# A change to a kernel

A Trainium2 kernel in raw Bass. Each change is traced through the code before it is run; then its result is given, and at the end why.

## The inputs

From the reference program:

~~~python
kernel_name = 'mk_conv_preact_d4_conv_nchw256_r4_dbd8c4'
~~~

The reference program's inputs, by name, type and shape:

~~~text
x: float32 [8, 64, 56, 56]
L0_conv_w1: float32 [12, 64]
L0_conv_b1: float32 [12]
L0_conv_w2: float32 [576, 12]
L0_conv_b2: float32 [576]
L0_conv_ws: float32 [9, 64]
L0_conv_bs: float32 [9]
L0_conv_fn_std: float32 [576]
L1_conv_Wq: float32 [8, 64]
L1_conv_bq: float32 [8]
L1_conv_Wk: float32 [8, 64]
L1_conv_bk: float32 [8]
L1_conv_Wv: float32 [64, 64]
L1_conv_bv: float32 [64]
L2_conv_weight: float32 [64, 64, 3, 3]
L2_conv_bias: float32 [64]
L3_conv_q_w: float32 [16, 64]
L3_conv_k_w: float32 [16, 64]
L3_conv_v_w: float32 [64, 64]
~~~

## The kernel

This version passes the check below. Parts that the changes do not touch are left out, as marked.

~~~python
from contextlib import ExitStack
import concourse.bass as bass
from concourse import mybir
F32 = mybir.dt.float32
F32R = mybir.dt.float32r
BF16 = mybir.dt.bfloat16
ALU = mybir.AluOpType
ACT = mybir.ActivationFunctionType
X = mybir.AxisListType.X
ds = bass.ds
B, C, H, W = 8, 64, 56, 56
P = 2 * C
GROUPS = B // 2
HW = H * W
ROWS = 8
CH = ROWS * W
NJ = HW // CH
PW = W + 2
PADDED = PW * (H + 2) + 4
TAPS = 9
MID = 12
# ... lines 22 to 25 left out
SP2 = 2 * PW
NSP = H // 2
PART = 2 * TAPS
SPREADS = 6
FIRST_KEYS = 3
PITCH = 32
QC = 128
NQ = -(-HW // QC)
KROWS = 6 * DK
SQ = 32
BLK = 128
HWQ = -(-HW // BLK) * BLK
FINISH_STEP = 3
TILES = NJ * NJ
GROUP_TILES = (NJ - 1) * TILES
PSLOTS = 5
# ... lines 42 to 59 stand in the diff
SUM_STEP = 14
ROW_LOADS = 4
ACT_BLOCKS = 3
ACT_TILES = ACT_BLOCKS * NJ
REST = ACT_BLOCKS * C
# ... lines 65 to 75 left out
def plan_banks():
    tiles, dens = {}, {}
    free = {4: (0.0, "nothing", 0), 5: (0.0, "nothing", 0), 7: (0.0, "nothing", 0)}
    def take(at, lasts, what, count):
        bank = min(free, key=lambda b: free[b][0])
        last = free[bank][1:]
# ... lines 82 to 85 left out
    for s in range(1, NJ):
        end = NQ * (s - 1) + SPLIT_STEP + 1
# ... lines 88 to 95 left out
    for k in range(NQ * (NJ - 1)):
        s, j = divmod(k, NQ)
        tiles[k] = []
        for n, (target, i) in enumerate(at.get(k, [])):
            reduced += 1
            if ORDER[i][0] < ACT_BLOCKS:
                summed += 1
                bank, last = take(k + 0.3 * n, 1.4, "summed", summed)
            else:
                bank, last = take(k + 0.3 * n, 0.9, "reduced", reduced)
            tiles[k].append((target, i, reduced, summed, bank, last))
        if j == FINISH_STEP - 1 and s:
            dens[s - 1] = take(k + 0.8, 1.5, "transposed", 2 * (s - 1) + 1)
    return tiles, dens
TILES_AT, DEN_BANK = plan_banks()
# ... lines 111 to 126 stand in the diff
    return max(j, 1) + 1
POOL_SUMS = pool_sums_upto(NQ - 1)
GROUP_SUMMED = (NJ - 1) * ACT_TILES
def build(nc, x, weights, vectors, cst, out):
    with ExitStack() as ctx:
        def sb(name, shape, dt=F32):
            return ctx.enter_context(nc.sbuf_tensor(name, shape, dt))
        def sem(name):
            return ctx.enter_context(nc.semaphore(name))
        xin = sb("xin", [P, HW])
        xw = sb("xw", [P, HW])
        xnp = sb("xnp", [P, PADDED])
# ... lines 139 to 144 left out
        cs = sb("cs", [P, CCOLS])
# ... lines 146 to 156 left out
        ve = sb("ve", [P, 1])
        rstd = sb("rstd", [P, 1])
# ... lines 159 to 164 stand in the diff
        cf = sb("cf", [P, TAPS])
        sf = sb("sf", [SP2, NSP * 2, TAPS])
        sf2 = sb("sf2", [SP2, NSP * 2, TAPS])
        sfs = sb("sfs", [SP2, 6, NSP * 2])
        wsm = sb("wsm", [P, 3])
        sfp = sb("sfp", [SP2, NSP, 3, PITCH], BF16)
# ... lines 171 to 176 left out
        VT = sb("VT", [QC, NQ, P])
# ... lines 178 to 202 left out
        PS = ctx.enter_context(nc.psum_tensor("PS", [P, 8, 512], F32))
        small = PS[:, 7, :]
        ACCB = 4
        OB = 6
        FB = 4
        SFB = 5
        front = PS[:, FB, :]
# ... lines 210 to 212 left out
        def pad_rows_at(t, off, n):
            return t[:, ds(off, n * PW)].rearrange("p (r w) -> p r w", w=PW)[:, :, 0:W]
        def rows(ap):
            return ap.rearrange("p (r w) -> p r w", w=W)
        def wcol(name):
            return wz[:, COLS[name][0]:COLS[name][1]]
        def v(name, n=P):
            return vec[0:n, VEC[name][0]:VEC[name][1]]
# ... lines 221 to 226 stand in the diff
        borders = sem("borders_zeroed")
        consts = sem("constants_ready")
# ... lines 229 to 231 left out
        x_loaded = sem("x_loaded")
# ... lines 233 to 241 left out
        xn_ready = [sem(f"xn_ready_{i}") for i in range(4)]
        mid_ready = sem("mid_ready")
        y1_ready = sem("y1_ready")
        y_ready = sem("y_ready")
# ... lines 246 to 284 left out
        mx_ready = sem("max_scores_ready")
        mx_free = sem("max_bank_free")
# ... lines 287 to 297 left out
        mx_summed = sem("max_scores_summed")
# ... lines 299 to 304 left out
        recip = sem("reciprocals_ready")
# ... lines 306 to 312 stand in the diff
            sp.dma_start(xin[:, :], x[0]).then_inc(x_loaded, 16)
            few, sel = COLS["conv"][0], CST["sel"][0]
            for dst, src in ((cs[:, 0:sel], cst[:, 0:sel]), (vec[:, :], vectors), (wz[:, 0:few], weights[:, 0:few])):
                sp.dma_start(dst, src).then_inc(w_loaded, 16)
            for dst, src in ((cs[:, sel:], cst[:, sel:]), (wz[:, few:], weights[:, few:])):
                sp.dma_start(dst, src).then_inc(taps_loaded, 16)
            sp.sem_inc(stored, 16)
            for loaded in (q_first, k_first, k_rest, q_rest):
                sp.sem_inc(loaded, 16)
            for first in (ocopy, d_ready, recip, fin_done):
                sp.sem_inc(first, 1)
# ... lines 324 to 330 left out
            def store(g):
                for s in range(NJ + 1):
                    if s:
                        c = slice((s - 1) * CH, s * CH)
                        sp.wait_ge(fin_done, NJ * g + s + 1)
                        sp.dma_start(out[g][:, c], xw[:, c]).then_inc(stored, 16)
                    if s < NJ - 1:
                        sp.wait_ge(mp_turned, (NJ - 1) * g + s + 1)
# ... lines 339 to 345 left out
            def group(g, last):
                sp.wait_ge(part_h, NJ * g + 1)
                spread(Qa, 0, 0, CH, q_first)
                sp.wait_ge(part_m, NJ * g + 1)
                spread(Qa, 1, 0, CH, q_first)
                sp.wait_ge(part_h, NJ * g + FIRST_KEYS)
                spread(Ka, 0, 0, FIRST_KEYS * CH, k_first)
                sp.wait_ge(part_l, NJ * g + 1)
                spread(Qa, 2, 0, CH, q_first)
                sp.wait_ge(part_m, NJ * g + FIRST_KEYS)
                spread(Ka, 1, 0, FIRST_KEYS * CH, k_first)
                sp.wait_ge(part_l, NJ * g + FIRST_KEYS)
                spread(Ka, 2, 0, FIRST_KEYS * CH, k_first)
                for part, ready in enumerate((part_h, part_m, part_l)):
                    sp.wait_ge(ready, NJ * g + NJ)
                    spread(Ka, part, FIRST_KEYS * CH, HW, k_rest)
                for part in range(3):
                    spread(Qa, part, CH, HW, q_rest)
# ... lines 364 to 370 stand in the diff
        def low_part(dve, g, j):
            c = slice(j * CH, (j + 1) * CH)
# ... lines 373 to 376 left out
        def _(dve):
            nc.vector.memset(xnp[:, :], 0.0).then_inc(borders, 1)
# ... lines 379 to 384 left out
            def centre_weights():
# ... lines 386 to 388 left out
                nc.vector.reduce_sum(wsm[:, 2:3], v("bs"), X).then_inc(consts, 1)
# ... lines 390 to 392 left out
                nc.vector.scalar_tensor_tensor(out=v("bs"), in0=wsm[:, 2:3].to_broadcast([P, TAPS]),
                                               scalar=-1.0 / TAPS, in1=v("bs"), op0=ALU.mult,
                                               op1=ALU.add).then_inc(consts, 1)
            def tap_constants():
                dve.wait_ge(taps_loaded, 2 * 16)
                nc.vector.tensor_copy(selb[:, :, :], cs[0:3 * PITCH, CST["sel"][0]:CST["sel"][1]]
                                      .rearrange("p (t c) -> p t c", t=TAPS))
                nc.vector.tensor_copy(identb[:, :], identf)
                nc.vector.tensor_scalar(tneg, wcol("conv"), -THRESHOLD, None, ALU.is_lt)
                nc.vector.tensor_scalar(wcol("conv"), wcol("conv"), THRESHOLD, None, ALU.is_gt).then_inc(ternary, 1)
                dve.wait_ge(ternary, 1)
                nc.vector.tensor_tensor(wt[:, :], wcol("conv"), tneg, ALU.subtract).then_inc(ternary, 1)
            n = [0]
            def link(g, ins):
                n[0] += 1
                ins.then_inc(dve_step, 1)
                dve.wait_ge(dve_step, LINKS * g + n[0])
            def chunk_stats(src, j):
                return nc.vector.bn_stats(st6[:, j, :], src[:, j * CH:(j + 1) * CH])
            def mean_var(g, layer, last):
                link(g, last)
                nc.vector.memset(idle[:, :], 0.0)
                nc.vector.bn_aggr(mv[:, :], st6[:, :, :].rearrange("p a b -> p (a b)")).then_inc(gn_mean[layer], 1)
            def squares(g, layer, bank):
                dve.wait_ge(gn_pm[layer], g + 1)
                link(g, nc.vector.tensor_tensor(dm[:, :], mv[:, 0:1], bank[:, 0:1], ALU.subtract))
                nc.vector.scalar_tensor_tensor(out=sq[:, :], in0=dm[:, :], scalar=dm[:, :], in1=mv[:, 1:2],
                                               op0=ALU.mult, op1=ALU.add).then_inc(gn_sq[layer], 1)
            def var_eps(g, layer, bank):
                dve.wait_ge(gn_pv[layer], g + 1)
                nc.vector.tensor_scalar(ve[:, :], bank[:, 1:2], 1e-5, None, ALU.add).then_inc(gn_ve[layer], 1)
            def bias(g, layer, bank):
                dve.wait_ge(gn_rstd[layer], g + 1)
                nc.vector.scalar_tensor_tensor(out=nb[:, :], in0=bank[:, 0:1], scalar=-1.0, in1=rstd[:, :],
                                               op0=ALU.mult, op1=ALU.mult).then_inc(gn_nb[layer], 1)
# ... lines 428 to 432 left out
            def front_stats(g):
                n[0] = 0
                dve.wait_ge(x_loaded, 16 * g + 16)
                for i in range(NJ - 1):
                    chunk_stats(xin, i)
                mean_var(g, 0, chunk_stats(xin, NJ - 1))
            def front_bias(g):
                bias(g, 0, front)
# ... lines 441 to 451 stand in the diff
                link(g, nc.vector.tensor_tensor(ysq[:, :], yf[:, :], yf[:, :], ALU.mult))
                link(g, nc.vector.reduce_sum(ys[:, 2:3], ysq[:, :], X))
                nc.vector.tensor_scalar(ys[:, 3:4], ys[:, 2:3], 1.0 / (TAPS - 1), None,
                                        ALU.mult).then_inc(yvar_ready, 1)
            def front_channel_filter(g):
                dve.wait_ge(ysd_ready, g + 1)
                link(g, nc.vector.tensor_scalar(ys[:, 5:6], ys[:, 4:5], 1e-10, None, ALU.add))
# ... lines 459 to 465 stand in the diff
                dve.wait_ge(sfT_ready, g + 1)
                link(g, nc.vector.tensor_tensor(
                    sf[:, :, :], PS[0:SP2, SFB, 0:2 * NSP * TAPS].rearrange("p (n t) -> p n t", t=TAPS),
                    v("bs", SP2).unsqueeze(1).to_broadcast([SP2, 2 * NSP, TAPS]), ALU.add))
                link(g, nc.vector.tensor_tensor(sf2[:, :, :], sf[:, :, :], sf[:, :, :], ALU.mult))
                nc.vector.reduce_sum(sfs[:, 2, :], sf2[:, :, :], X).then_inc(sfvar_ready, 1)
            def front_parts(g):
# ... lines 473 to 480 left out
                link(g, nc.vector.reciprocal(sfs[:, 3, :], sfs[:, 0, :]))
                link(g, nc.vector.scalar_tensor_tensor(out=sf[:, :, :], in0=sf[:, :, :], scalar=GAIN_OVER_K,
                                                       in1=per_pixel(3), op0=ALU.mult, op1=ALU.mult))
                sfv = sf[:, :, :].rearrange("p (n b) t -> p n (b t)", b=2)
                sf2v = sf2[:, :, :].rearrange("p (n b) t -> p n (b t)", b=2)
                link(g, nc.vector.tensor_copy(sfp[:, :, 0, 0:PART], sfv))
                link(g, nc.vector.tensor_tensor(sf2v, sfv, sfp[:, :, 0, 0:PART], ALU.subtract))
# ... lines 488 to 493 stand in the diff
                    k = NJ * g + j
                    dve.wait_ge(tap_ready, TAPS * k + t + 1)
                    if t % 2 == 0:
                        dve.wait_ge(tap_added, PE_TAPS * k + t // 2 + 1)
                    elif t < 7:
# ... lines 499 to 501 left out
                    nc.vector.scalar_tensor_tensor(
                        out=rows(prod[:, t, :]), in0=rows(PS[:, t % TAP_BANKS, 0:CH]), scalar=cf[:, t:t + 1],
                        in1=pad_rows_at(xnp, j * (ROWS * PW) + (t // 3) * PW + t % 3, ROWS),
                        op0=ALU.mult, op1=ALU.mult).then_inc(prod_ready, 1)
                def l0_sum(j, odd):
# ... lines 507 to 509 left out
                    nc.vector.tensor_tensor(xw[:, ds(j * CH, CH)], PS[:, ACCB + odd, 0:CH], pu[:, 2, :],
# ... lines 511 to 517 stand in the diff
                            if t == 4:
                                l0_sum(j - 1, 1 - odd)
                            tap(j, t)
                dve.wait_ge(l0_done, NJ * (g + 1) + 1)
                for i in range(NJ - 2):
                    chunk_stats(xw, i)
# ... lines 524 to 527 left out
                nc.vector.tensor_tensor(pooled[:, 1:2], dm[:, :], rstd[:, :], ALU.mult).then_inc(pooled_ready, 1)
                dve.wait_ge(km_ps, g + 1)
                link(g, nc.vector.tensor_tensor(km[:, 0:1], small[0:2 * CR, 20:21], v("bk", 2 * CR), ALU.add))
                nc.vector.tensor_tensor(km[:, 1:2], km[:, 0:1], v("bq", 2 * CR), ALU.mult).then_inc(km_ready, 1)
                dve.wait_ge(u_ps, g + 1)
                link(g, nc.vector.tensor_copy(uc[:, :], small[:, 21:23]))
                nc.vector.tensor_scalar(U[:, :], halfm, uc[:, 0:1], None, ALU.mult).then_inc(U_ready, 1)
# ... lines 535 to 537 left out
                for j in range(NJ):
# ... lines 539 to 541 left out
                    nc.vector.scalar_tensor_tensor(out=gated[:, j % 2, :], in0=PS[:, j % 3, 0:CH], scalar=v("bv"),
                                                   in1=att[:, j % 2, :], op0=ALU.add,
                                                   op1=ALU.mult).then_inc(gated_ready, 1)
# ... lines 545 to 548 left out
                for j in range(NJ):
                    dve.wait_ge(xn_ready[2], NJ * g + j + 1)
# ... lines 551 to 553 left out
                for j in range(NJ):
                    c = slice(j * CH, (j + 1) * CH)
                    dve.wait_ge(conv_ready, NJ * g + j + 1)
                    nc.vector.scalar_tensor_tensor(out=xw[:, c], in0=PS[:, j, 0:CH], scalar=v("bc"), in1=xw[:, c],
                                                   op0=ALU.add, op1=ALU.add).then_inc(l2_done, 1)
# ... lines 559 to 571 left out
                def max_tile(target, i, n, bank):
                    b, t = ORDER[i]
                    dve.wait_ge(mx_ready, GROUP_TILES * g + n)
                    nc.vector.reduce_max(nmt[:, target % 2, b, t:t + 1], PS[0:BLK, bank, 0:CH], X,
                                         negate=True).then_inc(mx_free, 1)
# ... lines 577 to 582 left out
                def split_high(target):
# ... lines 584 to 586 left out
                    nc.vector.tensor_reduce(mpv[:, 0, :], peaks, X, ALU.min).then_inc(mxstep, 1)
# ... lines 588 to 593 left out
                def split_low(sidx):
                    dve.wait_ge(mxstep, 2 * sidx + 2)
                    with nc.allow_low_precision(reason="bfloat16 parts of a float32 maximum, which add up to it"):
                        nc.vector.reduce_sum(mpv[:, 2, :], nm[:, :, :], X).then_inc(negm, 1)
# ... lines 598 to 602 left out
                def column_sums(sidx):
                    dve.wait_ge(dstep, sidx + 1)
                    nc.vector.reduce_sum(dcol[:, :], sme[:, :, :], X).then_inc(dcol_ready, 1)
                def turn_denominators(sidx, bank):
                    dve.wait_ge(d_ready, sidx + 2)
                    dve.wait_ge(fin_done, sidx + 1)
                    nc.vector.transpose(Rr[:, :], PS[:, bank, 0:CH]).then_inc(rstep, 1)
# ... lines 610 to 612 left out
                def turn_back(sidx):
                    dve.wait_ge(rstep, 2 * sidx + 2)
# ... lines 615 to 638 stand in the diff
                        if j == FINISH_STEP and s:
                            invert(sidx - 1)
                        if j == FINISH_STEP + 1 and s:
                            turn_back(sidx - 1)
                        if j == SPLIT_STEP + 1 and s < NJ - 1:
                            split_middle(sidx + 1)
                    for j in range(NQ):
# ... lines 646 to 656 left out
                        if j == SPLIT_STEP and s < NJ - 1:
                            dve.wait_ge(mx_free, GROUP_TILES * g + TILES * (s + 1))
# ... lines 659 to 676 left out
            front_stats(0)
            centre_weights()
            squares(0, 0, front)
            var_eps(0, 0, front)
# ... lines 681 to 691 stand in the diff
        def _(act):
            act.sem_inc(pv_done, PSLOTS)
# ... lines 694 to 710 left out
            def front_spatial_filter(g, j):
                act.wait_ge(sft_ready, NJ * g + j + 1)
                nc.scalar.activation(rows(SF[:, j * CH:(j + 1) * CH]), pad_rows(sTb[0:3 * PITCH, j % 2, :], 0, ROWS),
                                     ACT.Copy).then_inc(SF_ready, 1)
            def group(g, more):
# ... lines 716 to 769 left out
                def max_rows():
                    rowb = PS[KROWS:KROWS + 3, 7, :].bitcast(BF16)
                    act.wait_ge(mrow_ps, g + 1)
                    nc.scalar.activation(Qa[KROWS:KROWS + 3, :, 0:CH].rearrange("p h (b i) -> p b h i", i=C),
                                         rowb[:, 0:NJ * BLK].rearrange("p (b h i) -> p b h i", h=2, i=C),
                                         ACT.Copy).then_inc(mrow, 1)
                def copy_output(sidx):
                    act.wait_ge(pv_done, NQ * (sidx + 1) + PSLOTS)
                    act.wait_ge(fin_done, sidx + 1)
                    nc.scalar.activation(Osb[:, :], PS[:, OB, 0:CH], ACT.Copy).then_inc(ocopy, 1)
# ... lines 780 to 788 stand in the diff
                    for j in range(NQ):
                        k = NQ * s + j
# ... lines 791 to 802 left out
                        for target, i, n_reduced, _, bank, _ in TILES_AT.get(k - SUM_LAG, ()):
                            b, t = ORDER[i]
                            if b < ACT_BLOCKS:
                                act.wait_ge(mx_free, GROUP_TILES * g + n_reduced)
                                tile_sum(target, b, t, bank).then_inc(mx_summed, 1)
# ... lines 808 to 815 left out
                    if b == NJ - 1:
                        value_part(t)
# ... lines 818 to 830 stand in the diff
        def _(pool):
            pool.sem_inc(psum_pool, POOL_SUMS)
# ... lines 833 to 843 left out
                nc.gpsimd.tensor_tensor(rstd[:, :], ve[:, :], mhalf[:, :], ALU.pow).then_inc(gn_rstd[layer], 1)
            def channel_root(g):
# ... lines 846 to 852 stand in the diff
                    nc.gpsimd.tensor_tensor(pu[:, 0, :], prod[:, 1, :], prod[:, 3, :], ALU.add).then_inc(pool_step, 1)
                    pool.wait_ge(pool_step, POOL_STEPS * (k + 1) + 1)
                    nc.gpsimd.tensor_tensor(pu[:, 1, :], pu[:, 0, :], xin[:, ds(j * CH, CH)], ALU.add).then_inc(pool_step, 1)
                    pool.wait_ge(pool_step, POOL_STEPS * (k + 1) + 2)
                    pool.wait_ge(prod_ready, TAPS * k + 6 + TAP_BANKS)
                    nc.gpsimd.tensor_tensor(pu[:, 0, :], pu[:, 1, :], prod[:, 5, :], ALU.add).then_inc(pool_step, 1)
# ... lines 859 to 861 left out
                    nc.gpsimd.tensor_tensor(pu[:, 2, :], pu[:, 0, :], prod[:, 7, :], ALU.add).then_inc(pooltaps, 1)
                power(g, 1)
                for j in range(NJ):
                    c = slice(j * CH, (j + 1) * CH)
                    pool.wait_ge(gated_ready, NJ * g + j + 1)
                    nc.gpsimd.tensor_tensor(xw[:, c], xw[:, c], gated[:, j % 2, :], ALU.add).then_inc(l1_done, 1)
                power(g, 2)
                power(g, 3)
                def finish(sidx, s):
                    pool.wait_ge(ocopy, sidx + 2)
                    pool.wait_ge(recip, sidx + 2)
                    nc.gpsimd.tensor_tensor(fin[:, :], Osb[:, :], Rr[:, :], ALU.mult).then_inc(fin_step, 1)
                    pool.wait_ge(fin_step, sidx + 1)
                    nc.gpsimd.tensor_tensor(xw[:, ds(s * CH, CH)], xw[:, ds(s * CH, CH)], fin[:, :],
                                            ALU.add).then_inc(fin_done, 1)
                def scale_sums(sidx, s):
# ... lines 878 to 880 left out
                    nc.gpsimd.tensor_tensor(sme[:, :, :], sm[:, s % 2, :, :], ef[:, :, :], ALU.mult).then_inc(dstep, 1)
                def superblock(sidx, s, first):
                    for j in range(1, NQ):
                        if j == SCALE_STEP:
# ... lines 885 to 891 stand in the diff
                        if j == 1:
                            nc.gpsimd.tensor_tensor(accQ[:, :, REST:CH], Pb[:, 0, :, REST:CH], Pb[:, 1, :, REST:CH],
                                                    ALU.add).then_inc(psum_pool, 2)
                            continue
                        if j == TO_ACCP:
                            pool.wait_ge(d_ready, sidx + 1)
                        pool.wait_ge(psum_pool, POOL_SUMS * (sidx + 1) + pool_sums_upto(j) - 1)
                        nc.gpsimd.tensor_tensor((accQ if j < TO_ACCP else accP)[0:r, :, REST:CH],
                                                (accQ if j <= TO_ACCP else accP)[0:r, :, REST:CH],
                                                Pb[0:r, j % PSLOTS, :, REST:CH], ALU.add).then_inc(psum_pool, 1)
                        if j == FINISH_STEP + 5 and not first:
# ... lines 903 to 905 left out
                    superblock(NJ * g + s, s, False)
                superblock(NJ * g + NJ - 1, NJ - 1, False)
# ... lines 908 to 914 stand in the diff
        def _(pe):
            mm = nc.tensor.matmul
# ... lines 917 to 922 left out
            def pair_mean(g, layer, bank):
                pe.wait_ge(gn_mean[layer], g + 1)
                mm(bank[:, 0:1], pair, mv[:, 0:1], start=True, stop=True).then_inc(gn_pm[layer], 1)
            def pair_var(g, layer, bank):
                pe.wait_ge(gn_sq[layer], g + 1)
                mm(bank[:, 1:2], pair, sq[:, :], start=True, stop=True).then_inc(gn_pv[layer], 1)
            def front_mid(g):
                pe.wait_ge(pooled_ready, 2 * g + 1)
# ... lines 931 to 946 stand in the diff
                    pe.wait_ge(sfp_ready, g + 1)
                if j >= 2:
                    pe.wait_ge(SF_ready, NJ * g + j - 1)
                for i in range(4):
                    last = nc.tensor.transpose(sTb[0:3 * PITCH, j % 2, i * SP2:(i + 1) * SP2],
                                               sfp[:, 4 * j + i, :, :].rearrange("p a b -> p (a b)"),
                                               identb[0:SP2, 0:SP2])
                last.then_inc(sft_ready, 1)
            def group(g, more):
# ... lines 956 to 976 left out
                def taps(j, odd, first):
                    for t in range(TAPS):
                        spread_tap(j, t)
                        if t in (1, 2) and not first:
                            add_tap(j - 1, 1 - odd, 4 + 2 * t)
                        if t in (3, 5, 7):
# ... lines 983 to 989 stand in the diff
                add_tap(NJ - 1, 0, TAPS - 1)
                pair_stats(1, 2)
                pe.wait_ge(pooled_ready, 2 * g + 2)
                mm(small[0:2 * CR, 20:21], wcol("wk"), pooled[:, 1:2], start=True, stop=True).then_inc(km_ps, 1)
# ... lines 994 to 996 left out
                mm(small[:, 22:23], half8[0:2 * CR], km[:, 1:2], start=True, stop=True).then_inc(u_ps, 1)
                keep_busy(2)
                for j in range(NJ):
                    pe.wait_ge(xn_ready[1], NJ * g + j + 1)
# ... lines 1001 to 1006 left out
                    mm(PS[:, 3 + j % 3, 0:CH], U[:, :], xnj, start=True, stop=True).then_inc(l1_ps, 1)
                pair_stats(2, 6)
                def convolve(j, need):
                    for src, ready in ((xh, xh_ready), (xl, xl_ready)):
                        pe.wait_ge(ready, NJ * g + need)
                        for t in range(TAPS):
                            last = mm(PS[:, j, 0:CH], wt[:, t * P:(t + 1) * P],
# ... lines 1014 to 1020 stand in the diff
                for j in range(NJ):
                    pe.wait_ge(xn_ready[3], NJ * g + j + 1)
                    mm(PS[0:4 * DK, j, 0:CH], wcol("qk3"), xnf[:, j * CH:(j + 1) * CH],
                       start=True, stop=True).then_inc(qk_ps, 1)
                def value_columns(i):
                    if i:
                        pe.wait_ge(v_ready, NJ * g + i)
                    for j in range(4 * i, min(4 * i + 4, NQ)):
                        r = key_rows(j)
                        last = mm(PS[0:r, 7, (j % 4) * P:(j % 4 + 1) * P], xnf[:, j * QC:j * QC + r], wcol("wv3"),
                                  start=True, stop=True)
                    last.then_inc(v_ps, 1)
                def tile_of(bank, s, b, t):
                    for h in range(2):
                        last = mm(PS[C * h:C * h + C, bank, 0:CH], Qa[0:KROWS, h, s * CH + b * C:s * CH + b * C + C],
                                  Ka[0:KROWS, h, t * CH:(t + 1) * CH], start=True, stop=True)
                    return last
                def wait_bank(last):
                    what, count = last
                    if what == "reduced":
                        pe.wait_ge(mx_free, GROUP_TILES * g + count)
                    elif what == "summed":
                        pe.wait_ge(mx_summed, GROUP_SUMMED * g + count)
                    elif what == "transposed":
                        pe.wait_ge(rstep, 2 * NJ * g + count)
                def max_tile(target, i, _, __, bank, last):
                    wait_bank(last)
                    tile_of(bank, target, *ORDER[i]).then_inc(mx_ready, 1)
                def max_rows():
                    rowb = PS[:, 7, :].bitcast(BF16)
                    pe.wait_ge(negm, NJ * g + 1)
                    for b in range(NJ):
                        last = nc.tensor.transpose(rowb[KROWS:KROWS + 3, b * BLK:(b + 1) * BLK], mpv[:, :, b], identb[:, :])
                    last.then_inc(mrow_ps, 1)
# ... lines 1055 to 1061 left out
                def denominators(sidx, bank):
                    pe.wait_ge(dcol_ready, sidx + 1)
                    for b in range(ACT_BLOCKS):
                        for h in range(2):
                            mm(PS[C * h:C * h + C, bank, b * C:(b + 1) * C], dcol[:, b:b + 1].to_broadcast([P, C]),
                               identf[:, C * h:C * h + C], start=True, stop=True)
                    pe.wait_ge(psum_pool, POOL_SUMS * (sidx + 2))
                    for h in range(2):
                        last = mm(PS[C * h:C * h + C, bank, REST:CH], ones[:, :], accP[:, h, REST:CH], start=True, stop=True)
                    last.then_inc(d_ready, 1)
                def front_at(j):
                    if j == FRONT_MEAN:
# ... lines 1074 to 1091 stand in the diff
                        if j == 0:
                            pe.wait_ge(ocopy, sidx + 1)
                        for h in range(2):
                            last = mm(PS[C * h:C * h + C, OB, 0:CH], VT[:, j, C * h:C * h + C],
                                      Pb[:, j % PSLOTS, h, :], start=(j == 0), stop=(j == NQ - 1))
                        last.then_inc(pv_done, 1)
                    for j in range(NQ):
                        k = NQ * s + j
                        tiles = list(TILES_AT.get(k, ()))
# ... lines 1101 to 1113 stand in the diff
                            max_tile(*tile)
                        if not j:
                            values(j)
                        if j == FINISH_STEP - 1 and s:
                            bank, last = DEN_BANK.get(s - 1, (7, ("nothing", 0)))
                            wait_bank(last)
# ... lines 1120 to 1152 left out
                if more:
                    pe.wait_ge(yvar_ready, g + 2)
                denominators(NJ * g + NJ - 1, 7)
# ... lines 1156 to 1168 stand in the diff
    c = np.zeros((P, CCOLS), np.float32)
    p = np.arange(P)
    c[:, 0:P] = np.eye(P)
# ... lines 1172 to 1181 stand in the diff
    import numpy as np
    import concourse.bacc as bacc
    from concourse.bass_utils import run_bass_kernel_spmd
    a = {k: np.asarray(w) for k, w in inputs.items()}
    arrays = {"x": a["x"].reshape(GROUPS, P, HW), "weights": np.zeros((P, WCOLS), np.float32),
              "vectors": np.zeros((P, VCOLS), np.float32), "cst": constants(np)}
    def put(name, block, at, row):
        col = COLS[name][0] + at
        arrays["weights"][row:row + block.shape[0], col:col + block.shape[1]] = block
    def put_vector(name, row, block):
        arrays["vectors"][row:row + block.shape[0], VEC[name][0]:VEC[name][1]] = block
    w2 = a["L0_conv_w2"].reshape(C, TAPS, MID)
    wc = a["L2_conv_weight"].reshape(C, C, TAPS)
    for h in range(2):
        put("w1", a["L0_conv_w1"].T, MID * h, C * h)
        put("ws", a["L0_conv_ws"].T, TAPS * h, C * h)
        put("wv", a["L1_conv_Wv"].T, C * h, C * h)
        put("wk", a["L1_conv_Wk"].T, CR * h, C * h)
        put("wq", a["L1_conv_Wq"], C * h, CR * h)
        q_col, k_col = COLS["qk3"][0], COLS["qk3"][0] + 2 * DK
        arrays["weights"][C * h:C * h + C, q_col + h:q_col + 2 * DK:2] = a["L3_conv_q_w"].T
# ... lines 1203 to 1210 stand in the diff
        put_vector("b1", MID * h, a["L0_conv_b1"].reshape(MID, 1))
        put_vector("bk", CR * h, a["L1_conv_bk"].reshape(CR, 1))
        put_vector("bq", CR * h, a["L1_conv_bq"].reshape(CR, 1))
        put_vector("bv", C * h, a["L1_conv_bv"].reshape(C, 1))
        put_vector("bc", C * h, a["L2_conv_bias"].reshape(C, 1))
# ... lines 1216 to 1223 left out
~~~

## The check

Each version is built for the chip and then run in the instruction-level simulator with its race detector on. The run must end, and the outputs must be finite and agree with the reference within bounds. A version can fail by a data race, a semaphore race, a deadlock, NaN or inf, wrong values, a read of memory that it has not written, or a refusal by the build. The simulator fills memory that was never written with NaN and refuses most reads of bytes that still belong to an earlier tile.

## Change 1, to the kernel above

~~~diff
--- before.py
+++ after.py
@@ -42,18 +42,17 @@
 TAP_BANKS = 3
 PE_TAPS = TAPS // 2 + 1
 POOL_STEPS = 3
+TO_ACCP = 5
 SPLIT_STEP = 17
-FRONT_STATS = SPLIT_STEP + 2
+FRONT_STATS = (3, 5, 7, 9, 11, 13, 15)
 FRONT_MEAN = 20
 FRONT_XN = (24, 26, 27, 28, 29, 30, 31)
-FRONT_SF = FRONT_XN[0] + 3
-FRONT_SQUARES = 8
-FRONT_ROOT = 11
-FRONT_Y = 12
-FRONT_CENTRE = 15
-FRONT_TR = (16, 17, 18, 19, 20, 21, 22)
-FRONT_CF = 20
-TO_ACCP = 5
+FRONT_ROWS = {30: (0, 16), 33: (16, 28)}
+FRONT_Y = 31
+FRONT_CF = 35
+FRONT_SQUARES = 33
+FRONT_ROOT = 36
+FRONT_TR = (43, 44, 45, 46, 47, 48, 49)
 SUM_LAG = 2
 FACTOR_STEPS = (6, 8, 10)
 SCALE_STEP = 12
@@ -111,16 +110,16 @@
 COLS = {}
 _at = 0
 for _name, _n in (("w1", 2 * MID), ("ws", PART), ("wv", P), ("wk", 2 * CR), ("qk3", 4 * DK), ("wv3", P),
-                  ("w2", TAPS * P), ("wq", P), ("conv", TAPS * P)):
+                  ("wq", P), ("conv", TAPS * P)):
     COLS[_name] = (_at, _at + _n)
     _at += _n
 WCOLS = _at
 VEC = {"b2": (0, 9), "fn": (9, 18), "b1": (18, 19), "bk": (19, 20), "bq": (20, 21), "bv": (21, 22),
-       "bc": (22, 23), "bs": (23, 32)}
-VCOLS = 32
+       "bc": (22, 23), "bs": (23, 32), "mask": (32, 32 + MID), "w2": (32 + MID, 32 + MID + TAPS * MID)}
+VCOLS = 32 + MID + TAPS * MID
 CST = {"ident": (0, P), "pair": (P, 2 * P), "half": (2 * P, 3 * P), "half8": (3 * P, 4 * P),
-       "sel": (4 * P, (4 + TAPS) * P)}
-CCOLS = (4 + TAPS) * P
+       "half12": (4 * P, 5 * P), "sel": (5 * P, (5 + TAPS) * P)}
+CCOLS = (5 + TAPS) * P
 def key_rows(j):
     return min(QC, HW - j * QC)
 def pool_sums_upto(j):
@@ -159,6 +158,8 @@
         nb = sb("nb", [P, 1])
         pooled = sb("pooled", [P, 2])
         y1 = sb("y1", [2 * MID, 1])
+        y1d = sb("y1d", [2 * MID, MID])
+        y2 = sb("y2", [P, TAPS, MID])
         yf = sb("yf", [P, TAPS])
         ysq = sb("ysq", [P, TAPS])
         ys = sb("ys", [P, 6])
@@ -221,6 +222,7 @@
         identf = cs[:, CST["ident"][0]:CST["ident"][1]]
         pair = cs[:, CST["pair"][0]:CST["pair"][1]]
         halfm = cs[:, CST["half"][0]:CST["half"][1]]
+        half12 = cs[:, CST["half12"][0]:CST["half12"][1]]
         half8 = cs[:, CST["half8"][0]:CST["half8"][1]]
         w_loaded = sem("weights_loaded")
         taps_loaded = sem("tap_weights_loaded")
@@ -306,7 +308,7 @@
         fin_step = sem("normalised")
         fin_done = sem("l3_chunk_done")
         stored = sem("stored")
-        FRONT_LINKS, LINKS = 23, 31
+        FRONT_LINKS, LINKS = 26, 34
         block = ctx.enter_context(nc.Block())
         @block.sync
         def _(sp):
@@ -364,7 +366,7 @@
                 if not last:
                     sp.dma_start(xin[:, :], x[g + 1]).then_inc(x_loaded, 16)
                 store(g)
-            with sp.Fori(0, GROUPS - 1) as g:
+            for g in range(0, GROUPS - 1):
                 group(g, False)
             group(GROUPS - 1, True)
             sp.wait_ge(stored, 16 * (NJ * GROUPS + 1))
@@ -441,11 +443,15 @@
                 nc.vector.tensor_tensor(pooled[:, 0:1], dm[:, :], rstd[:, :], ALU.mult).then_inc(pooled_ready, 1)
             def front_mid(g):
                 dve.wait_ge(mid_ready, g + 1)
-                nc.vector.tensor_scalar(y1[:, :], front[0:2 * MID, 2:3], v("b1", 2 * MID), 0.0,
-                                        ALU.add, ALU.max).then_inc(y1_ready, 1)
+                link(g, nc.vector.tensor_scalar(y1[:, :], front[0:2 * MID, 2:3], v("b1", 2 * MID), 0.0,
+                                                ALU.add, ALU.max))
+                nc.vector.tensor_scalar(y1d[:, :], v("mask", 2 * MID), y1[:, 0:1], None, ALU.mult).then_inc(y1_ready, 1)
             def front_centre(g):
                 dve.wait_ge(y_ready, g + 1)
-                link(g, nc.vector.tensor_tensor(yf[:, :], small[:, 8:8 + TAPS], v("b2"), ALU.add))
+                link(g, nc.vector.tensor_tensor(y2[:, :, :], v("w2").rearrange("p (t m) -> p t m", m=MID),
+                                                small[:, 8:8 + MID].unsqueeze(1).to_broadcast([P, TAPS, MID]), ALU.mult))
+                link(g, nc.vector.reduce_sum(ysq[:, :], y2[:, :, :], X))
+                link(g, nc.vector.tensor_tensor(yf[:, :], ysq[:, :], v("b2"), ALU.add))
                 link(g, nc.vector.reduce_sum(ys[:, 0:1], yf[:, :], X))
                 link(g, nc.vector.tensor_scalar(ys[:, 1:2], ys[:, 0:1], 1.0 / TAPS, None, ALU.mult))
                 link(g, nc.vector.tensor_scalar(yf[:, :], yf[:, :], ys[:, 1:2], None, ALU.subtract))
@@ -459,7 +465,6 @@
                 link(g, nc.vector.reciprocal(ys[:, 0:1], ys[:, 5:6]))
                 link(g, nc.vector.scalar_tensor_tensor(out=cf[:, :], in0=yf[:, :], scalar=ys[:, 0:1], in1=v("fn"),
                                                        op0=ALU.mult, op1=ALU.mult))
-                assert n[0] == FRONT_LINKS, n[0]
             def per_pixel(i):
                 return sfs[:, i, :].unsqueeze(2).to_broadcast([SP2, 2 * NSP, TAPS])
             def front_sum_squares(g):
@@ -488,6 +493,7 @@
                 link(g, nc.vector.tensor_copy(sfp[:, :, 1, 0:PART], sf2v))
                 nc.vector.tensor_tensor(sfp[:, :, 2, 0:PART], sf2v, sfp[:, :, 1, 0:PART],
                                         ALU.subtract).then_inc(sfp_ready, 1)
+                assert n[0] == FRONT_LINKS, n[0]
             def group(g, more):
                 n[0] = FRONT_LINKS
                 def tap(j, t):
@@ -511,7 +517,7 @@
                                             ALU.add).then_inc(l0_done, 1)
                 for t in range(TAPS):
                     tap(0, t)
-                with dve.Fori(0, NJ // 2) as i:
+                for i in range(0, NJ // 2):
                     for odd in (1, 0):
                         j = 2 * i + 2 - odd
                         for t in range(TAPS):
@@ -615,24 +621,28 @@
                     nc.vector.transpose(Rr[:, :].rearrange("p (a b) -> p a b", b=SQ),
                                         Rc[:, :].unsqueeze(2).to_broadcast([P, CH // SQ, SQ])).then_inc(recip, 1)
                 def front_at(j):
-                    if j == FRONT_STATS:
-                        assert n[0] == LINKS, n[0]
-                        front_stats(g + 1)
+                    if j in FRONT_STATS:
+                        dve.wait_ge(x_loaded, 16 * (g + 2))
+                        last = chunk_stats(xin, FRONT_STATS.index(j))
+                        if j == FRONT_STATS[-1]:
+                            assert n[0] == LINKS, n[0]
+                            n[0] = 0
+                            mean_var(g + 1, 0, last)
                     elif j == FRONT_MEAN:
                         squares(g + 1, 0, front)
                         var_eps(g + 1, 0, front)
                     elif j == FRONT_MEAN + 3:
                         front_bias(g + 1)
-                    elif j == NQ:
+                    elif j == NQ + 2:
                         front_mid(g + 1)
-                    elif j == NQ + FRONT_SQUARES:
+                    elif j == FRONT_Y + 1:
+                        front_centre(g + 1)
+                    elif j == FRONT_CF:
+                        front_channel_filter(g + 1)
+                    if j == FRONT_SQUARES + 1:
                         front_sum_squares(g + 1)
-                    elif j == NQ + FRONT_ROOT + 1:
+                    elif j == FRONT_ROOT + 1:
                         front_parts(g + 1)
-                    elif j == NQ + FRONT_CENTRE:
-                        front_centre(g + 1)
-                    elif j == NQ + FRONT_CF + 1:
-                        front_channel_filter(g + 1)
                 def superblock(s):
                     sidx = NJ * g + s
                     def between(j):
@@ -681,11 +691,11 @@
             front_bias(0)
             front_mid(0)
             tap_constants()
+            front_centre(0)
+            front_channel_filter(0)
             front_sum_squares(0)
             front_parts(0)
-            front_centre(0)
-            front_channel_filter(0)
-            with dve.Fori(0, GROUPS - 1) as g:
+            for g in range(0, GROUPS - 1):
                 group(g, True)
             group(GROUPS - 1, False)
         @block.scalar
@@ -780,9 +790,9 @@
                 def front_at(j):
                     if j in FRONT_XN:
                         front_normalise(g + 1, FRONT_XN.index(j))
-                    if j - NQ - 1 in FRONT_TR:
-                        front_spatial_filter(g + 1, FRONT_TR.index(j - NQ - 1))
-                    if j == NQ + FRONT_ROOT:
+                    if j - 1 in FRONT_TR:
+                        front_spatial_filter(g + 1, FRONT_TR.index(j - 1))
+                    if j == FRONT_ROOT:
                         front_root(g + 1)
                 def superblock(s):
                     sidx = NJ * g + s
@@ -818,13 +828,15 @@
                 max_rows()
                 for s in range(NJ):
                     superblock(s)
+                if more:
+                    front_spatial_filter(g + 1, NJ - 1)
                 copy_output(NJ * g + NJ - 1)
             for j in range(NJ):
                 front_normalise(0, j)
             front_root(0)
             for j in range(NJ):
                 front_spatial_filter(0, j)
-            with act.Fori(0, GROUPS - 1) as g:
+            for g in range(0, GROUPS - 1):
                 group(g, True)
             group(GROUPS - 1, False)
         @block.gpsimd
@@ -846,7 +858,7 @@
                 pool.wait_ge(yvar_ready, g + 1)
                 nc.gpsimd.tensor_tensor(ys[:, 4:5], ys[:, 3:4], phalf[:, :], ALU.pow).then_inc(ysd_ready, 1)
             def group(g, more):
-                with pool.Fori(0, NJ) as j:
+                for j in range(0, NJ):
                     k = NJ * g + j
                     pool.wait_ge(pooltaps, k + 1)
                     pool.wait_ge(prod_ready, TAPS * k + 4 + TAP_BANKS)
@@ -885,7 +897,7 @@
                             scale_sums(sidx, s)
                         if more and s == NJ - 2 and j == FRONT_MEAN + 2:
                             power(g + 1, 0)
-                        if more and s == NJ - 1 and j == FRONT_CF:
+                        if more and s == NJ - 1 and NQ + j == FRONT_Y + 3:
                             channel_root(g + 1)
                         r = key_rows(j)
                         pool.wait_ge(exp_done, NQ * sidx + j + 1)
@@ -908,7 +920,7 @@
                 finish(NJ * g + NJ - 1, NJ - 1)
             power(0, 0)
             channel_root(0)
-            with pool.Fori(0, GROUPS - 1) as g:
+            for g in range(0, GROUPS - 1):
                 group(g, True)
             group(GROUPS - 1, False)
         @block.tensor
@@ -931,16 +943,14 @@
                 mm(front[0:2 * MID, 2:3], wcol("w1"), pooled[:, 0:1], start=True, stop=True).then_inc(mid_ready, 1)
             def front_channel_filter(g):
                 pe.wait_ge(y1_ready, g + 1)
-                for t in range(TAPS):
-                    last = mm(small[:, 8 + t:9 + t], wcol("w2")[0:2 * MID, t * P:(t + 1) * P], y1[:, :],
-                              start=True, stop=True)
-                last.then_inc(y_ready, 1)
-            def filter_rows(g, i):
-                if i % 4 == 0:
-                    pe.wait_ge(xn_ready[0], NJ * g + i // 4 + 1)
-                last = mm(PS[0:SP2, SFB, i * PART:(i + 1) * PART], xnp[:, (2 * i + 1) * PW + 1:(2 * i + 3) * PW + 1],
-                          wcol("ws"), start=True, stop=True)
-                if i == NSP - 1:
+                mm(small[:, 8:8 + MID], half12[0:2 * MID, :], y1d[:, :], start=True, stop=True).then_inc(y_ready, 1)
+            def filter_rows(g, first, end):
+                for i in range(first, end):
+                    if i % 4 == 0:
+                        pe.wait_ge(xn_ready[0], NJ * g + i // 4 + 1)
+                    last = mm(PS[0:SP2, SFB, i * PART:(i + 1) * PART], xnp[:, (2 * i + 1) * PW + 1:(2 * i + 3) * PW + 1],
+                              wcol("ws"), start=True, stop=True)
+                if end == NSP:
                     last.then_inc(sfT_ready, 1)
             def front_transpose(g, j):
                 if j == 0:
@@ -983,7 +993,7 @@
                             add_tap(j, odd, t - 3)
                 pe.wait_ge(SF_ready, NJ * (g + 1))
                 taps(0, 0, True)
-                with pe.Fori(0, NJ // 2) as i:
+                for i in range(0, NJ // 2):
                     taps(2 * i + 1, 1, False)
                     taps(2 * i + 2, 0, False)
                 add_tap(NJ - 1, 0, TAPS - 3)
@@ -1014,7 +1024,7 @@
                                       pad_rows_at(src, j * (ROWS * PW) + (t // 3) * PW + t % 3, ROWS),
                                       start=(src is xh and t == 0), stop=(src is xl and t == TAPS - 1))
                     last.then_inc(conv_ready, 1)
-                with pe.Fori(0, NJ - 1) as j:
+                for j in range(0, NJ - 1):
                     convolve(j, j + 2)
                 convolve(NJ - 1, NJ)
                 pair_stats(3, 5)
@@ -1074,18 +1084,15 @@
                         pair_mean(g + 1, 0, front)
                     elif j == FRONT_MEAN + 1:
                         pair_var(g + 1, 0, front)
-                    elif j == NQ:
+                    elif j == NQ + 1:
                         front_mid(g + 1)
-                    elif j == NQ + FRONT_Y:
+                    elif j == FRONT_Y:
                         pe.wait_ge(recip, NJ * g + NJ)
                         front_channel_filter(g + 1)
-                    if j - NQ in FRONT_TR:
-                        front_transpose(g + 1, FRONT_TR.index(j - NQ))
-                def filter_at(s, j, place):
-                    i = NQ * (s - NJ + 2) + j - FRONT_SF
-                    if more and s >= NJ - 2 and 0 <= i < NJ:
-                        for r in ((0,), (1,), (2, 3))[place]:
-                            filter_rows(g + 1, 4 * i + r)
+                    if j in FRONT_ROWS:
+                        filter_rows(g + 1, *FRONT_ROWS[j])
+                    if j in FRONT_TR:
+                        front_transpose(g + 1, FRONT_TR.index(j))
                 def superblock(s):
                     sidx = NJ * g + s
                     def values(j):
@@ -1101,13 +1108,11 @@
                         pe.wait_ge(exp_done, NQ * sidx + j + 1)
                         if j:
                             values(j)
-                        filter_at(s, j, 0)
                         for h in range(2):
                             if j < NQ - 2 or s < NJ - 1:
                                 if j == NQ - 2 and h == 0:
                                     pe.wait_ge(mrow_loaded, 16 * ROW_LOADS * ((NJ - 1) * g + s + 1))
                                 scores(k + 2, s + (j >= NQ - 2), h)
-                            filter_at(s, j, 1 + h)
                             if tiles:
                                 max_tile(*tiles.pop(0))
                         for tile in tiles:
@@ -1156,13 +1161,12 @@
             pair_mean(0, 0, front)
             pair_var(0, 0, front)
             front_mid(0)
-            for i in range(NSP):
-                filter_rows(0, i)
+            filter_rows(0, 0, NSP)
             front_channel_filter(0)
             pe.wait_ge(ternary, 2)
             for j in range(NJ):
                 front_transpose(0, j)
-            with pe.Fori(0, GROUPS - 1) as g:
+            for g in range(0, GROUPS - 1):
                 group(g, True)
             group(GROUPS - 1, False)
 def constants(np):
@@ -1172,10 +1176,11 @@
     c[:, P:2 * P] = 0.5 * (p[:, None] // 2 == p[None, :] // 2)
     c[:, 2 * P:3 * P] = p[:, None] // C == p[None, :] // C
     c[0:2 * CR, 3 * P:4 * P] = p[0:2 * CR, None] // CR == p[None, :] // C
+    c[0:2 * MID, 4 * P:5 * P] = p[0:2 * MID, None] // MID == p[None, :] // C
     for part in range(3):
         for h in range(2):
             for t in range(TAPS):
-                a = 4 * P + t * P + C * h
+                a = 5 * P + t * P + C * h
                 c[part * PITCH + h * TAPS + t, a:a + C] = 1.0
     return c
 def kernel(**inputs):
@@ -1203,8 +1208,9 @@
         arrays["weights"][C * h:C * h + C, k_col + h:k_col + 2 * DK:2] = a["L3_conv_k_w"].T
         put("wv3", a["L3_conv_v_w"].T, C * h, C * h)
         for t in range(TAPS):
-            put("w2", w2[:, t].T, t * P + C * h, MID * h)
             put("conv", wc[:, :, t].T, t * P + C * h, C * h)
+        put_vector("w2", C * h, w2.reshape(C, TAPS * MID))
+        put_vector("mask", MID * h, np.eye(MID, dtype=np.float32))
         put_vector("b2", C * h, a["L0_conv_b2"].reshape(C, TAPS))
         put_vector("fn", C * h, a["L0_conv_fn_std"].reshape(C, TAPS))
         put_vector("bs", C * h, np.broadcast_to(a["L0_conv_bs"], (C, TAPS)))
~~~

### Trace

1. Hunks, in order.
- Constants: `FRONT_STATS` changes from step 19 to (3,...,15). `FRONT_ROWS`, `FRONT_Y`, `FRONT_CF`, `FRONT_SQUARES`, `FRONT_ROOT` and `FRONT_TR` become absolute steps. `FRONT_MEAN = 20` stays.
- `w2` moves from `COLS` to `VEC`, with a new `mask`; `half12` enters `CST`.
- New SBUF tensors are `y1d` and `y2`; `LINKS` becomes 26/34.
- Every `Fori` becomes a Python `for`.
- DVE: `front_mid` builds a diagonal, `front_centre` applies w2, and statistics are spread over seven steps.
- ACT: the last spatial filter moves after the last superblock. Pool: `channel_root` moves.
- PE: one matmul replaces nine, filter rows come in two batches, and transposes move to 43..49.
- Host packing follows.

2. Is the new w2 arithmetic right? `y1d` is [24, 12]: `mask` is an identity per half, times `y1`. `half12[p,c]` is 1 where `p // 12 == c // 64`. The matmul over 24 rows leaves `small[c, 8+m]` = y1 of c's half. `y2[c,t,m]` multiplies it by `w2.reshape(C, TAPS * MID)`, the t-major order used by the view. The reduction over m gives [P, 9] in `ysq`, and `b2` is added. Values agree with the nine matmuls.

3. Are the new operands loaded and legal? `sel` now begins at 5*128, so `cs[:, 0:sel]` carries `half12`; `vec[:, :]` carries `w2` and `mask`; both are in the `w_loaded` group. `y2` has one SBUF and one PSUM input, within the one PSUM tensor input that the Trainium skill allows a VectorE instruction. `wz` loses 1152 columns, more than the additions.

4. Do the link counts hold? `front_mid` gains one link and `front_centre` two: 23+3 = 26 and 31+3 = 34. The front assertion moves to the end of `front_parts`, now last in both the prologue (mid, centre, channel, squares, parts) and the group (27, 32, 35, 34, 37). At step 15 `n` must be 34 before reset; the eight non-front links precede the superblocks as far as printed. Semaphore waits become 34*(g+1)+1 for the next group, which fits.

5. Do the unrolled loops keep their indices? `range(0, NJ // 2)` gives i = 0, 1, 2, so j = 1,2 then 3,4 then 5,6, with `add_tap(NJ - 1, ...)` after. `range(0, NJ - 1)` gives j = 0..5 and then 6. Group trips are 0,1,2, then 3. All waits use the same formulas.

6. Does the moved front deadlock in the last superblock (front index 25 + j)? PE step 26 `front_mid` feeds DVE step 27. PE step 31 waits `recip` at NJ*g+NJ, given by `turn_back` at DVE step 29, before DVE waits for `y_ready` at 32. Pool's root at 34 waits for `yvar_ready` from 32, and DVE waits for it at 35. PE rows at 33 need seven normalised chunks; ACT's seventh is at 31. DVE squares at 34, root at 36, parts at 37, transposes from 43. Each producer comes first.

7. Is the seventh transpose consumed? PE steps 43..49 produce j = 0..6. ACT's `j - 1 in FRONT_TR` reaches only j = 49, six filters. The added `front_spatial_filter(g + 1, NJ - 1)` supplies the seventh, and the next group's `pe.wait_ge(SF_ready, NJ * (g + 1))` precedes its taps. The bank of `sTb` is in lines left out.

8. Bank 7: denominators of superblock NJ-2 go there by default at step 27. They are transposed before `recip`, and PE writes `small[:, 8:20]` only after that wait. The final `denominators(..., 7)` waits for `yvar_ready` at g+2, which follows the read of `small` through the DVE links. The removed later position is therefore not missed here.

9. Which wait left with the old statistics place? Formerly `front_stats` ran at DVE step 19, after step 17's `dve.wait_ge(mx_free, GROUP_TILES * g + TILES * (s + 1))`. Hence `gn_mean` meant that every `reduce_max` of superblock NJ-2 had completed. Now `mean_var(g + 1, 0, last)` runs at step 15, and `gn_mean` can rise before the tiles of steps 16 and 17 are reduced.

10. What does PE touch under that semaphore? At step 20, `pair_mean` does only `pe.wait_ge(gn_mean[layer], g + 1)` and writes `front[:, 0:1]`, bank 4, column 0. Bank 4 is one of the pool {4, 5, 7} in `plan_banks`; a tile there fills columns 0..447, read by `reduce_max` on DVE and, for blocks below 3, by `tile_sum` on ACT. No `wait_bank` guards `pair_mean`.

11. Does another wait cover the last bank-4 tile? PE's `wait_bank` waits for the previous user of a bank when placing the next tile; the final tile in each bank has no successor there. PE's step-20 `exp_done` follows ACT's iteration 19, which handles tiles of step 17 (lag 2), but ACT waits for `mx_free` only when `b < ACT_BLOCKS`. A closing DVE-only tile (blocks 3..6) is then not covered. `mrow_loaded` is first waited for at step 23, after the write. `ORDER` and the rest of PE's superblock are left out, so cover through ACT, or an unseen wait, is possible.

12. Would that be a fault? The engines are independent. The Trainium skill's PSUM page says that a TensorE write and a VectorE read of one bank and quadrant must be separated by a semaphore. Column 0 of bank 4 is also the same bytes. DVE lagging PE by a few steps would read the mean matmul's result as a score, and nothing printed orders the two accesses.

13. The other places: `st6` and `mv` are rewritten at 3..15, long after layer 3 consumed them. `xin` is guarded by `x_loaded` at 16*(g+2), the right count. `cf` written at 35 has its readers in the finished taps.

14. Weighing: arithmetic, counts and step order close. The one opening is bank 4: the early `gn_mean` no longer implies that the last score maxima are read. It depends on the hidden tile order, so it is likely rather than certain. The forecast is a data race on PSUM bank 4 between `pair_mean` and the last `reduce_max`, with passing the main alternative.

Verdict before the run: it fails with a data race (chance of passing: 45 in 100).

### Result

The version failed with a data race.

~~~text
PsumBankConflict: PSUM bank conflict (core 0): PE WRITE(PS) and the earlier DVE READ(PS) both use PSUM bank 4, partitions 0-31, and nothing orders them: the earlier instruction is DVE instruction #619 and engine PE is only synchronized with DVE instructions through #618.
Prior Instruction I-1669 : DVE TensorReduce wait:S[max_scores_ready]>=293 out=[dt.float32@nmt_set+47:[[98, 128], [1, 1]]] in=[dt.float32@PS_set+2048:[[4096, 128], [1, 448]]] op=AluOpType.max axis=AxisListType.X negate=True  update:S[max_bank_free]++1
Current Instruction I-15778 :  PE Matmult wait:S[gn_mean_0]>=2 out=[dt.float32@PS_set+2048:[[4096, 128], [1, 1]]] in=[dt.float32@mv_set:[[2, 128], [1, 1]], dt.float32@cs_set+128:[[1792, 128], [1, 128]]] start_tensor_calc=True stop_tensor_calc=True tile_size=(128, 128) tile_position=(0, 0)  update:S[gn_pair_mean_0]++1
~~~

## Trying a fix

Steps 9 to 11 found this: PE's `pair_mean`, waiting only for `gn_mean_0` >= 2, writes bank 4 while DVE #619, the reduction of tile 293 of 294, is unordered. PE must wait for `mx_free` at `GROUP_TILES * (g + 1)` before it, keeping the early statistics.

~~~diff
--- before.py
+++ after.py
@@ -1082,4 +1082,5 @@
                 def front_at(j):
                     if j == FRONT_MEAN:
+                        pe.wait_ge(mx_free, GROUP_TILES * (g + 1))
                         pair_mean(g + 1, 0, front)
                     elif j == FRONT_MEAN + 1:
~~~

The wait covers all 294 maxima of each group, so the mean matmul follows every DVE read of bank 4. DVE already waits for the same count at step 17 and first needs the matmul at step 20, so no cycle appears. The front writes banks 5 and 7 later, behind `xn_ready` and `recip`. The remaining risk is a second fault in the moved filter work or in ACT's unseen reads of bank 4. Chance of passing: 80 in 100.

The patched version passed the check.

The run confirms that the wait orders the mean matmul behind all 294 reductions, and that the build and the other waits hold with it; the patched version was not run on a chip. Steps 9 to 11 found the missing order; the instruction number and tile 293 come from the message. That the wait makes no cycle rested partly on left-out lines of the tile plan and of PE's superblock, and the run ended without a deadlock. The patch cures the fault and keeps every edit of the change. It gives up the overlap of that matmul with the last reductions, also those in banks 5 and 7. ACT's `tile_sum` reads get no wait of their own, and the run reported no conflict on them.

## Why change 1 failed

The deciding rule is on the PSUM page of the Trainium skill: accesses by TensorE and VectorE to one bank and quadrant need semaphore order. Before change 1 that order came through `gn_mean`, raised in `front_stats` at step 19, behind all of the group's reductions on DVE and behind DVE's `mx_free` wait at step 17, which for s = 5 asks for them. Change 1 raises `gn_mean` at step 15, ahead of the last reductions and of that wait. On silicon the result could be wrong: `PSUM_COLLISION` and wrong reads if the two accesses meet, or an overwritten score in column 0 if the matmul writes first; not run.

The trace in hindsight. The forecast was right. Step 9 decided it, by finding the `mx_free` wait that `gn_mean` used to carry; steps 10 and 11 named bank 4, `pair_mean` and a closing tile outside ACT's blocks, and the message shows block 6, column 5, at `nmt_set+47`. Step 11 rested partly on left-out lines, `ORDER` and the rest of PE's superblock; the message settles that no unseen wait covered the reported reduction. Steps 4 and 7 also leaned on lines left out. The patched version keeps every edit of change 1, so the arithmetic, link counts, front step order and bank 7 order of steps 2 to 8 passed the check together there; no run tested one of those hunks alone.

To carry over. When a producer is moved earlier on its engine, list the instructions and waits it used to follow, and check whether a consumer on another engine relied on its semaphore to know that earlier accesses to shared memory, here reads of a PSUM bank, had finished.
